# A change to a kernel

A Trainium2 kernel in raw Bass. Each change is traced through the code before it is run; then its result is given, and at the end why.

## The inputs

The reference program's inputs, by name, type and shape:

~~~text
L0_attn_x: float32 [2, 2048, 256]
L0_attn_Wq: float32 [256, 256]
L0_attn_Wk: float32 [256, 256]
L0_attn_Wv: float32 [256, 512]
L0_attn_Wg: float32 [256, 512]
L0_attn_Wgk1: float32 [256, 16]
L0_attn_Wgk2: float32 [16, 256]
L0_attn_bgk2: float32 [256]
L0_attn_Wo: float32 [512, 256]
L0_attn_g_norm_weight: float32 [128]
L0_ffn_Wr: float32 [256, 8]
L0_ffn_W1: float32 [8, 256, 384]
L0_ffn_W2: float32 [8, 384, 256]
L0_ffn_W3: float32 [8, 256, 384]
L1_attn_ln_gamma: float32 [256]
L1_attn_ln_beta: float32 [256]
L1_attn_W_in: float32 [256, 1024]
L1_attn_conv_w: float32 [512, 1, 4]
L1_attn_conv_b: float32 [512]
L1_attn_A_log: float32 [16]
L1_attn_B_mat: float32 [16, 512]
L1_attn_C_mat: float32 [512, 16]
L1_attn_D_vec: float32 [512]
L1_attn_Wd: float32 [512, 512]
L1_attn_bd: float32 [512]
L1_attn_W_out: float32 [512, 256]
L1_ffn_Wq: float32 [2048, 256]
L1_ffn_keys: float32 [8, 128, 2, 128]
L1_ffn_W_in: float32 [512, 256]
L1_ffn_W_out: float32 [256, 512]
L1_ffn_in_a: float32 [4096, 256]
L1_ffn_in_b: float32 [4096, 512]
L1_ffn_out_a: float32 [4096, 512]
L1_ffn_out_b: float32 [4096, 256]
L2_attn_W_ret: float32 [256, 256]
L2_attn_b_ret: float32 [256]
L2_attn_ln1_scale: float32 [256]
L2_attn_ln1_bias: float32 [256]
L2_attn_W1: float32 [256, 1024]
L2_attn_b1: float32 [1024]
L2_attn_W2: float32 [1024, 256]
L2_attn_b2: float32 [256]
L2_attn_ln2_scale: float32 [256]
L2_attn_ln2_bias: float32 [256]
L2_ffn_k0: bool [512, 1024]
L2_ffn_k1: bool [1024, 1024]
L2_ffn_k2: bool [1024, 256]
L2_ffn_s0: float32 []
L2_ffn_s1: float32 []
L2_ffn_s2: float32 []
L3_attn_q_proj_weight: float32 [256, 256]
L3_attn_k_proj_weight: float32 [256, 256]
L3_attn_v_proj_weight: float32 [256, 256]
L3_attn_o_proj_weight: float32 [256, 256]
L3_ffn_theta: float32 [256, 256]
L3_ffn_phi: float32 [256, 256]
L3_ffn_theta_noise: float32 [256, 256]
L3_ffn_phi_noise: float32 [256, 256]
~~~

## The kernel

This version passes the check below. Parts that the changes do not touch are left out, as marked.

~~~python
from contextlib import ExitStack
import concourse.bass as bass
from concourse import mybir
ALU = mybir.AluOpType
ACT = mybir.ActivationFunctionType
F32 = mybir.dt.float32
F32R = mybir.dt.float32r
BF16 = mybir.dt.bfloat16
U32 = mybir.dt.uint32
I32 = mybir.dt.int32
U8 = mybir.dt.uint8
AX = mybir.AxisListType
T = 4096
# ... lines 14 to 19 left out
class Step:
    def __init__(self, sem, by=1):
        self.sem, self.by, self.n, self.at, self.known = sem, by, 0, {}, False
    def tick(self, *key):
        self.n += self.by
        self.at[key] = self.n
        return self.sem, self.by
    def has(self, *key):
        if not self.known or any(isinstance(k, int) and k < 0 for k in key):
            return self.sem, self.at.get(key, 0) if self.known else 0
        return self.sem, self.at[key]
    def now(self):
        return self.sem, self.n
    def total(self):
        return self.sem, max(self.at.values(), default=0)
class Stage:
    def __init__(self, sem, name):
        self.pe, self.dve, self.act, self.pool = (Step(sem(f"{name}_{e}")) for e in ("pe", "dve", "act", "pool"))
# ... lines 38 to 41 left out
        self.tiles, self.slot, self.before, self.empty = tiles, {}, {}, {}
# ... lines 43 to 49 left out
        self.slot[key], self.before[key], self.last[i] = i, self.last[i], key
# ... lines 51 to 57 left out
    def tile(self, *key):
        return self.tiles[self.slot.get(key, 0)]
    def emptied(self, step, *key):
        if (step, key) not in self.empty.setdefault(key, []):
            self.empty[key].append((step, key))
        return step.tick(*key)
class Mute:
    def then_inc(self, *_):
        return self
# ... lines 67 to 75 left out
    def wait_ge(self, sem, value):
        if self.eng is not None and value > self.seen.get(id(sem), 0):
            self.seen[id(sem)] = value
            self.eng.wait_ge(sem, value)
# ... lines 80 to 124 left out
def build(nc, d, out):
    ctx = ExitStack()
    with ctx:
# ... lines 128 to 130 left out
            def sb(name, shape, dt=F32):
                return stack.enter_context(nc.sbuf_tensor(name, shape, dt))
# ... lines 133 to 143 left out
        sb = alloc(ctx)
        PAIR = [ctx.enter_context(nc.psum_tensor(f"ps{i}", [128, 2, 512], F32)) for i in range(4)]
        PS = [PAIR[i // 2][:, i % 2, :] for i in range(8)]
# ... lines 147 to 154 left out
        K = stage("const")
# ... lines 156 to 160 left out
        def both(t, n):
            return t[:, :, n * BW:(n + 1) * BW]
        def sp_start(sp):
            for n in range(0, NB, 2):
                sp.dma_start(both(xT, n), both(d["x"], n)).then_inc(*XIN[n].tick("x"))
        def act_start(act):
            for n in range(1, NB, 2):
                act.dma_start(both(xT, n), both(d["x"], n)).then_inc(*XIN[n].tick("x"))
        def pool_start(pool):
            pool.memset(ident[:, :], 0.0).then_inc(*K.pool.tick("ident0"))
            pool.wait_ge(*K.pool.has("ident0"))
            pool.affine_select(out=ident[:, :], in_=ident[:, :], compare_op=ALU.not_equal, fill=1.0, base=0,
                               pattern=[[-1, 128]], channel_multiplier=1).then_inc(*K.pool.tick("ident"))
# ... lines 174 to 188 left out
        def pe_norm(pe, S, ps, key, src, ready, sq, rs, by_log=False):
# ... lines 190 to 206 left out
            for c in range(4):
                m = chain(pe, p[:, c * 128:(c + 1) * 128], [(rs[:, 4 + c:5 + c].broadcast_to([128, 128]), ident[:, :])])
            m.then_inc(*S.pe.tick(*key, "bc"))
        def dve_norm(dve, S, ps, key, src, xa, xa_free, rs, scale_bias=None, dst=None, dst_free=(), by_log=False):
# ... lines 211 to 213 left out
            dve.tensor_tensor(xa, src, p[:, None, :].broadcast_to([128, 2, BW]), ALU.subtract).then_inc(
# ... lines 215 to 223 left out
            dve.tensor_tensor(xa, xa, p[:, None, :].broadcast_to([128, 2, BW]), ALU.mult).then_inc(
# ... lines 225 to 232 left out
        def act_norm(act, S, ps, key, xa, sq, sq_free, rs, rs_free, keep_var=None, log_set=None):
# ... lines 234 to 250 left out
        def in_turn(gens, beside=None):
            beside = beside or iter(())
            for n in range(NB + 2):
# ... lines 254 to 258 left out
                if n > 1:
                    for _ in gens[n - 2]:
                        pass
                    next(beside, None)
                    next(beside, None)
            for _ in beside:
                pass
        def each_turn(gens):
            for n in range(NB + 2):
# ... lines 268 to 271 left out
                if n > 1:
                    for _ in gens[n - 2]:
                        pass
                yield
        def norm_all(S, ps, sqs, ready, xn):
            def pe_all(pe, beside=None):
                in_turn([pe_norm(pe, S, ps, (n,), both(xT, n), ready(n), sqs[n % 4], rstd[n % 4]) for n in range(NB)],
                        beside)
            def dve_all(dve, beside=None):
                in_turn([dve_norm(dve, S, ps, (n,), both(xT, n), both(xn, n), [], rstd[n % 4]) for n in range(NB)],
                        beside)
            def act_all(act, beside=None):
                in_turn([act_norm(act, S, ps, (n,), both(xn, n), sqs[n % 4], [S.pe.has(n - 4, "var")], rstd[n % 4],
                                  [S.pe.has(n - 4, "bc")]) for n in range(NB)], beside)
            return pe_all, dve_all, act_all
        def layer_end(eng, *names):
            for name in names:
                for step in stages[name].steps():
                    eng.wait_ge(*step.total())
            eng.wait_ge(XT.sem, max([v for k, v in XT.at.items() if k[0] in names], default=0))
        def layer0():
            TILES = 2 * T // 128 + 7
            NC = T // 128
            NXS, NGY = 6, 8
            ph = ExitStack()
            sb = alloc(ph)
            xn = sb("xn0", [128, 2, T])
# ... lines 299 to 309 left out
            S_ = sb("S", [128, 2, 128])
            Ss = sb("Ss", [128, 4, 128])
            U2 = sb("U2", [128, 2, 128])
            exa, exb = ([sb(f"{n_}{i}", [128, BW]) for i in range(2)] for n_ in ("exa", "exb"))
# ... lines 314 to 316 left out
            ebm, ebe, eem = (sb(n_, [128, 2, 4]) for n_ in ("ebm", "ebe", "eem"))
# ... lines 318 to 323 left out
            ioti = sb("ioti", [128, 128], I32)
            pioi = sb("pioi", [128, 1], I32)
            iot = sb("iot", [128, 128])
            pio = sb("pio", [128, 1])
            lg = sb("lg", [128, NC, 8])
            m8 = sb("m8", [128, NC, 8])
            ix = sb("ix", [128, NC, 8], U32)
# ... lines 331 to 333 left out
            inc = sb("inc", [128, 8, NC])
            pos = sb("pos", [128, 8, NC])
            tl, tinc, tb = (sb(n_, [128, 8, 1]) for n_ in ("tl", "tinc", "tb"))
            posf = sb("posf", [128, 2, NC])
            posu = sb("posu", [128, 2, NC], U32)
            fcmp = sb("fcmp", [128, TILES, 8])
# ... lines 340 to 348 stand in the diff
                return moe_[:, at:at + n]
            xs = [part(i * 256, 256) for i in range(NXS)]
            ys = [part((NXS + i) * 256, 256) for i in range(3)]
            xsT = [part((NXS + 3 + i) * 256, 256).rearrange("p (a b) -> p a b", a=2) for i in range(2)]
            sil, hT = ([part((NXS + 5 + k) * 256 + i * 384, 384).rearrange("p (a b) -> p a b", a=3) for i in range(2)] for k in (0, 3))
            ph.close()
            Gy = [[FW[i // 4][:, (2 * (i % 4) + s) * 256:(2 * (i % 4) + s + 1) * 256] for s in range(2)] for i in range(NGY)]
            xtok = [FW[c // 9][:, (c % 9) * 256:(c % 9 + 1) * 256] for c in range(NC)]
            F1 = [f[:, 0:768].rearrange("p (k c) -> p k c", k=2) for f in FW]
# ... lines 358 to 364 stand in the diff
            qh, kh = [QK[:, i, :] for i in range(2)], [QK[:, 2 + i, :] for i in range(2)]
            cv, dv = ([t_[:, :].rearrange("p (c t) -> p c t", c=4) for t_ in ts] for ts in (exa, exb))
            W0, ROWS = load("w0"), load("rows")
            XSL, FWL = [load(f"xs{i}") for i in range(NXS)], [load(f"fw{i}") for i in range(4)]
            YSO, GYL = [load(f"ys{i}") for i in range(3)], [load(f"gy{i}") for i in range(2 * NGY)]
            LN, AT, FF = stage("ln0"), stage("gla"), stage("moe")
            psa, psf = banks(PS[0:4]), banks(PS[4:8])
            sqs = [part(i * 1024, 1024).rearrange("p (a b) -> p a b", a=2) for i in range(4)]
            names = ("ln0", "gla", "moe")
            def x_ln(n):
                return LN.dve.has(n, "bc")
# ... lines 376 to 385 stand in the diff
                        next(gen)
                        yield pace
                for _ in gen:
                    yield paces[-1][1]
            def weave_layer(attn, experts):
                marks = 2 * NC // HOT
                paces = ((NB + 2, NORM), (NC // 2, ROUTE), (1, PLACES), (marks, MARKS), (BEFORE, FIRST), (2 * TILES - 1, TILE), (1, LAST))
                for _ in on_clock((START, in_steps(attn, (1, 1.0))), (0.0, in_steps(experts, *paces))):
                    pass
            def sp(sp):
                for t_, n_ in ((Wr, "Wr"), (W1g, "Wgk1"), (Wq, "Wq"), (Wk, "Wk"), (Wv, "Wv"), (Wg, "Wg"), (Wo, "Wo")):
                    sp.dma_start(t_[:, :, :], d[n_]).then_inc(*W0.tick(n_))
                sp.dma_start(W2g[:, :], d["Wgk2"]).then_inc(*W0.tick("Wgk2"))
                sp.dma_start(vec[:, :], d["vec0"]).then_inc(*W0.tick("vec0"))
                for k in range(4):
                    c, e = 9 * k, min(9 * k + 9, NC)
# ... lines 402 to 410 stand in the diff
            def pe_attn(pe):
                def low(n):
                    p = psa.fill("g16", n)
                    pe.wait_ge(*x_ln(n))
                    pe.wait_all(psa.freed("g16", n))
                    chain(pe, p[0:16, :], [(W1g[:, k, :], blk(xn, k, n)) for k in range(2)]).then_inc(*AT.pe.tick("g16", n))
# ... lines 417 to 434 left out
                def within(n, c):
                    cs = slice(c * 128, (c + 1) * 128)
# ... lines 437 to 445 left out
                    for h in (0, 2, 1, 3):
                        hs = slice(64 * (h % 2), 64 * (h % 2) + 64)
# ... lines 448 to 459 left out
                def outputs(n, c):
                    cs = slice(c * 128, (c + 1) * 128)
# ... lines 462 to 474 left out
                def mean(n, i):
                    p = psa.fill("ms", n, i)
                    pe.wait_ge(*AT.act.has("sq", n, i))
                    pe.wait_all(psa.freed("ms", n, i))
                    pe.matmul(p[:, :], onesm[:, :], rms[i % 2][:, :], start=True, stop=True).then_inc(*AT.pe.tick("ms", n, i))
# ... lines 480 to 486 left out
                pe.wait_ge(*W0.total())
# ... lines 488 to 537 left out
            def pe_route(pe):
                pe.wait_ge(*W0.total())
                for c in range(0, NC, 2):
                    if c % 8 == 0:
# ... lines 542 to 544 left out
                        pe.wait_all(psf.freed("gate", c // 8))
                    p = psf.fill("rows", c)
                    pe.wait_ge(*x_ln(c // 4))
                    pe.wait_all(psf.freed("rows", c))
# ... lines 549 to 559 left out
            def pe_moe(pe):
# ... lines 561 to 566 left out
                pe.wait_all(psf.freed("rank"))
# ... lines 568 to 572 left out
                pe.wait_all(psf.freed("tok"))
# ... lines 574 to 583 left out
                def columns(i):
                    p = psf.fill("xT", i)
                    pe.wait_ge(*XSL[i % NXS].has(i))
                    pe.wait_all(psf.freed("xT", i))
# ... lines 588 to 590 left out
                def up(i):
                    pe.wait_ge(*FF.act.has("xT", i))
                    pe.wait_ge(*FWL[i % 4].has(i))
                    for F_, what in ((F1, "h"), (F3, "g")):
                        p = psf.fill(what, i)
                        pe.wait_all(psf.freed(what, i))
# ... lines 597 to 600 left out
                def down(i):
                    p = psf.fill("y", i)
                    pe.wait_ge(*FF.dve.has("g", i))
                    pe.wait_all(psf.freed("y", i))
# ... lines 605 to 616 left out
                for c in range(0, NC, 2):
                    p = psf.fill("moe", c)
                    pe.wait_all(psf.freed("moe", c))
                    for i in range(2):
                        pe.wait_ge(*FF.dve.has("both", c + i))
# ... lines 622 to 624 left out
                        q.then_inc(*FF.pe.tick("moe", c + i))
# ... lines 626 to 629 left out
            def dve_attn(dve):
# ... lines 631 to 639 left out
                def decays(n, j):
                    dve.wait_ge(*AT.dve.has("gk", n, j))
                    dve.wait_ge(*AT.act.has("ln", n, j))
                    dve.tensor_tensor(exb[j][:, :], exb[j][:, :], exa[j][:, :], ALU.subtract).then_inc(*AT.dve.tick("sub", n, j))
# ... lines 644 to 648 left out
                    dve.tensor_tensor(dv[j], cv[j], cv[j][:, :, 63:64].broadcast_to([128, 4, 128]), ALU.subtract).then_inc(
# ... lines 650 to 671 left out
                def within(n, c):
# ... lines 673 to 678 left out
                    for hh in range(2):
                        dve.tensor_tensor(at[c % 2][:, hh:4:2, :], psa.tile("a", n, c, hh)[:, 0:256].rearrange("p (h t) -> p h t", h=2),
                                          tri01[:, :, :].broadcast_to([128, 2, 128]), ALU.mult).then_inc(
# ... lines 682 to 759 left out
            def dve_route(dve):
                def own():
                    dve.wait_ge(*FF.dve.now())
                for g in range(NC // 8):
                    cs = range(8 * g, 8 * g + 8)
                    for _ in range(4):
                        yield
                    dve.wait_ge(*FF.pe.has("gate", g))
                    dve.tensor_copy(lg[:, 8 * g:8 * g + 8, :].rearrange("p a b -> p (a b)"), psf.tile("gate", g)[:, 0:64]).then_inc(
                        *psf.emptied(FF.dve, "gate", g))
# ... lines 770 to 777 left out
                dve.tensor_tensor(w8[:, 0, :], m8[:, :, 1], m8[:, :, 0], ALU.subtract).then_inc(*FF.dve.tick("w0"))
# ... lines 779 to 781 left out
                for s in range(2):
                    i = dve.tensor_tensor(oh[s][:, :, :], iot[:, 0:8, None].broadcast_to([128, 8, NC]),
                                          ixf[:, s:s + 1, :].broadcast_to([128, 8, NC]), ALU.is_equal)
# ... lines 785 to 793 left out
            def dve_places(dve):
                def own():
                    dve.wait_ge(*FF.dve.now())
                p = psf.tile("rank")
# ... lines 798 to 805 left out
                dve.scalar_tensor_tensor(out=pos[:, :, :], in0=iot[:, None, 0:NC].broadcast_to(wide), scalar=128.0,
                                         in1=inc[:, :, NC - 1:NC].broadcast_to(wide), op0=ALU.mult, op1=ALU.is_lt).then_inc(
# ... lines 808 to 813 left out
                dve.tensor_tensor(tb[:, :, :], tinc[:, :, :], tl[:, :, :], ALU.subtract)
                dve.tensor_tensor(fcmp[:, :, :], tinc[:, :, 0][:, None, :].broadcast_to([128, TILES, 8]),
                                  iot[:, 0:TILES, None].broadcast_to([128, TILES, 8]), ALU.is_le).then_inc(*FF.dve.tick("fcmp"))
                dve.tensor_tensor(pflat, iflat, counts, ALU.subtract).then_inc(*FF.dve.tick("pos0"))
                own()
                dve.tensor_tensor(pflat, pflat, rank, ALU.add).then_inc(*psf.emptied(FF.dve, "rank"))
                own()
                dve.scalar_tensor_tensor(out=pos[:, :, :], in0=tb[:, :, :].broadcast_to(wide), scalar=128.0, in1=pos[:, :, :],
# ... lines 822 to 831 left out
                dve.tensor_copy(posu[:, :, :], posf[:, :, :]).then_inc(*FF.dve.tick("posu"))
                dve.tensor_reduce(fe[:, :], fcmp[:, :, :], AX.X, ALU.add).then_inc(*FF.dve.tick("fe"))
                own()
                dve.tensor_scalar(fe[:, :], fe[:, :], 7.0, 128.0, ALU.min, ALU.mult).then_inc(*FF.dve.tick("fe8"))
                own()
                dve.tensor_scalar(fidx[:, :], fe[:, :], pio[:, 0:1], None, ALU.add).then_inc(*FF.dve.tick("fidx"))
                hi, lo, flat = phi[:, :, 0], plo[:, :, 0], posf[:, :, :].rearrange("p s c -> p (s c)")
                dve.tensor_scalar(hi, flat, 1 / 128, 63.5 / 128, ALU.mult, ALU.subtract).then_inc(*FF.dve.tick("hi0"))
                own()
                dve.tensor_scalar(hi, hi, 12582912.0, None, ALU.add).then_inc(*FF.dve.tick("hi1"))
                own()
                dve.tensor_scalar(hi, hi, 12582912.0, None, ALU.subtract).then_inc(*FF.dve.tick("phi"))
# ... lines 844 to 846 left out
            def dve_moe(dve):
                yield from each_turn([dve_norm(dve, LN, psf, (n,), both(xT, n), both(xn, n), [], rstd[n % 4], by_log=True)
# ... lines 849 to 852 left out
                for b in range(2 * NC // HOT):
                    ms = slice(b * HOT, (b + 1) * HOT)
                    dve.wait_ge(*FF.dve.has("plo"))
                    dve.wait_ge(*FF.pe.has("marks", b - 2))
                    dve.tensor_tensor(hi1[b % 2], iot[:, None, 0:TILES].broadcast_to([128, HOT, TILES]),
                                      phi[:, ms, :].broadcast_to([128, HOT, TILES]), ALU.is_equal).then_inc(*FF.dve.tick("hi", b))
                    dve.tensor_tensor(lo1[b % 2], iot[:, None, :].broadcast_to([128, HOT, 128]),
# ... lines 860 to 866 stand in the diff
                    dve.wait_ge(*FF.pe.has("y", i))
                    dve.tensor_copy(ys[i % 3][:, :], psf.tile("y", i)[:, 0:256]).then_inc(*psf.emptied(FF.dve, "y", i))
                for i in range(TILES):
                    dve.wait_ge(*FF.pe.has("y", i - 2))
                    dve.wait_ge(*FF.act.has("h", i))
                    dve.wait_ge(*FF.pe.has("g", i))
                    dve.tensor_tensor(hT[i % 2][:, :, :].rearrange("p a b -> p (a b)"),
                                      sil[i % 2][:, :, :].rearrange("p a b -> p (a b)"), psf.tile("g", i)[:, 0:384],
                                      ALU.mult).then_inc(*psf.emptied(FF.dve, "g", i), )
# ... lines 876 to 879 left out
                result(TILES - 1)
                yield from delay(AFTER)
                for c in range(0, NC, 2):
                    for i in range(2):
                        G0, G1 = Gy[(c + i) % NGY]
                        dve.wait_ge(*FF.dve.has("wb"))
                        dve.wait_ge(*GYL[2 * ((c + i) % NGY)].has(c + i))
# ... lines 887 to 889 left out
                        dve.wait_ge(*GYL[2 * ((c + i) % NGY) + 1].has(c + i))
                        dve.scalar_tensor_tensor(out=G0[:, :], in0=G1[:, :], scalar=w8[:, 3, c + i:c + i + 1], in1=G0[:, :],
                                                 op0=ALU.mult, op1=ALU.add).then_inc(*FF.dve.tick("both", c + i))
                    dve.wait_ge(*FF.pe.has("moe", c + 1))
                    dve.wait_ge(*x_before(c // 4))
                    ts = slice(c * 128, (c + 2) * 128)
                    dve.tensor_tensor(xT[:, :, ts], xT[:, :, ts], psf.tile("moe", c)[:, :].rearrange("p (m t) -> p m t", m=2),
                                      ALU.add).then_inc(*x_add(psf, c // 4, "moe", c))
                    yield
            def dve(dve):
                dve.memset(onef[:, :], 1.0)
                dve.memset(Ss[:, :, :], 0.0).then_inc(*AT.dve.tick("Ss0"))
                dve.wait_ge(*FF.pool.has("iota"))
# ... lines 903 to 908 stand in the diff
            def ln_exp(act):
                if table.get("now") != LN_EXP:
                    act.preload_act_table_set(LN_EXP)
                table["now"] = LN_EXP
            def act_attn(act):
                def decays(n, j):
                    act.wait_ge(*AT.dve.has("q", n - 1, j))
                    act.wait_ge(*W0.total())
# ... lines 917 to 953 left out
                def roots(n, h):
                    ln_exp(act)
                    for i in (h, h + 1):
                        act.wait_ge(*AT.pe.has("ms", n, i))
                        act.activation(rms[i % 2][:, :], psa.tile("ms", n, i)[:, :], ACT.Ln, bias=epsc[:, 0:1], scale=2.0
                                       ).then_inc(*psa.emptied(AT.act, "ms", n, i))
                    for i in (h, h + 1):
                        act.wait_ge(*AT.act.has("ms", n, i))
# ... lines 962 to 1006 left out
            def act_route(act):
                for c in range(0, NC, 2):
                    act.wait_ge(*FF.pe.has("rows", c))
                    p = psf.tile("rows", c)
                    for i in range(2):
                        a = act.activation(xtok[c + i], p[:, i * 256:(i + 1) * 256], ACT.Copy)
                    a.then_inc(*psf.emptied(FF.act, "rows", c))
# ... lines 1014 to 1017 left out
            def act_moe(act):
                yield from each_turn([act_norm(act, LN, psf, (n,), both(xn, n), sqs[n % 4], [LN.pe.has(n - 4, "var")], rstd[n % 4],
                                               [LN.pe.has(n - 4, "bc")], log_set=ln_exp) for n in range(NB)])
                yield from act_route(act)
                yield from delay(2 * NC // HOT + 1 + BEFORE)
                def columns(i):
                    act.wait_ge(*FF.pe.has("g", i - 2))
                    act.wait_ge(*FF.pe.has("xT", i))
                    act.activation(xsT[i % 2][:, :, :].rearrange("p a b -> p (a b)"), psf.tile("xT", i)[:, 0:256],
                                   ACT.Copy).then_inc(*psf.emptied(FF.act, "xT", i))
                columns(0)
                for i in range(TILES):
                    if i + 1 < TILES:
# ... lines 1031 to 1034 left out
                    act.activation(sil[i % 2][:, :, :].rearrange("p a b -> p (a b)"), psf.tile("h", i)[:, 0:384],
                                   ACT.Silu).then_inc(*psf.emptied(FF.act, "h", i))
                    yield
                    yield
                yield from delay(AFTER)
                for _ in range(0, NC, 2):
# ... lines 1041 to 1045 left out
            def pool_moe(pool):
                def weights(i):
                    pool.wait_ge(*FF.pe.has("y", i - 4))
                    pool.indirect_dma_start(out=FW[i % 4][:, :], out_offset=None, in_=d["F"],
                                            in_offset=bass.IndirectOffsetOnAxis(ap=fidx[:, i:i + 1], axis=0),
                                            bounds_check=1023, oob_is_err=False).then_inc(*FWL[i % 4].tick(i))
                def rows(i):
                    pool.wait_ge(*FF.pe.has("xT", i - NXS))
                    pool.indirect_dma_start(out=xs[i % NXS], out_offset=None, in_=XR,
# ... lines 1055 to 1063 stand in the diff
                for i in range(3):
                    weights(i)
# ... lines 1066 to 1097 stand in the diff
                pool.affine_select(out=tri01[:, :, :], in_=tri01[:, :, :], compare_op=ALU.is_ge, fill=0.0, base=0,
                                   pattern=[[0, 1], [1, 128]], channel_multiplier=-1).then_inc(*FF.pool.tick("tri"))
                pool.memset(tris[:, :], 1.0).then_inc(*FF.pool.tick("tris1"))
                pool.wait_ge(*FF.pool.has("tris1"))
                pool.affine_select(out=tris[:, :], in_=tris[:, :], compare_op=ALU.is_ge, fill=0.0, base=-1,
                                   pattern=[[1, 128]], channel_multiplier=-1).then_inc(*FF.pool.tick("tris"))
                pool.memset(resm[:, :, :], 1.0).then_inc(*FF.pool.tick("resm1"))
                pool.wait_ge(*FF.pool.has("resm1"))
                pool.memset(resm[:, :, 0:1], 0.0).then_inc(*FF.pool.tick("resm"))
                pool.memset(cres[:, :, :], 1.0).then_inc(*FF.pool.tick("cres1"))
# ... lines 1108 to 1117 stand in the diff
            ph = ExitStack()
            sb = alloc(ph)
            xn = sb("xn1", [128, 2, T])
            GA, GB = sb("gathA", [128, 8, 768]), sb("gathB", [128, 8, 768])
            Wi = sb("mWi", [128, 2, 1024])
# ... lines 1123 to 1141 left out
            mi = sb("mi", [128, 16, 8], U32)
            mif = sb("mif", [128, 16])
            idx = [sb(f"idx{i}", [128, 8], U32) for i in range(3)]
# ... lines 1145 to 1162 left out
            GAT = [[load(f"g{half}{h}") for h in range(8)] for half in range(2)]
# ... lines 1164 to 1172 left out
            def sp(sp):
                sp.dma_start(WqK, d["pWq"]).then_inc(*W1K.tick("pWq"))
                sp.dma_start(keys, d["keys"]).then_inc(*W1K.tick("keys"))
                for t_, n_ in ((Wi, "mWi"), (Wd, "mWd"), (Wu, "mWo"), (Bm, "mB"), (cw, "mcw")):
                    sp.dma_start(t_[:, :, :], d[n_]).then_inc(*W1M.tick(n_))
                for t_, n_ in ((Cm, "mC"), (Al, "mA"), (vec, "vec1")):
                    sp.dma_start(t_[:, :], d[n_]).then_inc(*W1M.tick(n_))
                for t_, n_ in ((Pi, "pWi"), (Po, "pWo")):
                    sp.dma_start(t_[:, :, :], d[n_]).then_inc(*W1P.tick(n_))
                layer_end(sp, *names)
            def act_moments(act, n):
                yield from act_norm(act, LN, psm, (n,), both(xn, n), sqs[n % 4], [LN.pe.has(n - 4, "var")], root[n], [],
                                    keep_var=vars_[:, 4 * n:4 * n + 4])
            def pe_keys(pe):
                for _ in range(10):
                    yield
                pe.wait_ge(*W1K.total())
# ... lines 1190 to 1198 left out
            def act_keys(act):
                for _ in range(10):
# ... lines 1201 to 1207 left out
            def no_keys():
                for _ in range(18):
# ... lines 1210 to 1214 left out
            class Slots:
                def __init__(self):
                    self.now = 0
                def to(self, slot):
                    while self.now < slot:
                        self.now += 1
                        yield
            def pe_mamba(pe):
                pe.wait_ge(*W1M.total())
# ... lines 1224 to 1230 left out
                for n in range(NB):
# ... lines 1232 to 1235 left out
                    for c in range(4):
                        m = pe.matmul(p[:, c * 128:(c + 1) * 128], again[:, 4 * n + c:4 * n + c + 1].broadcast_to([128, 128]),
# ... lines 1238 to 1303 left out
            def pe_peer(pe):
                for t in range(2):
                    yield from pe_route(pe, t)
                def first_half(t):
# ... lines 1308 to 1314 left out
                    pe.wait_ge(*W1P.total())
                    pe.wait_all(psk.freed("hid", t))
                    chain(pe, p[:, :], [(xn[:, k, ts], Pi[:, k, :]) for k in range(2)]).then_inc(*PR.pe.tick("hid", t))
                def finish(t):
# ... lines 1319 to 1321 left out
                    for m in range(2):
                        ms = slice(m * 128, (m + 1) * 128)
# ... lines 1324 to 1357 left out
            def dve_mamba(dve):
# ... lines 1359 to 1379 left out
                dve.wait_ge(*W1M.total())
# ... lines 1381 to 1642 left out
            def act(act):
# ... lines 1644 to 1646 left out
                act.wait_ge(*W1M.total())
# ... lines 1648 to 1652 left out
            def gather(pool, half, t, h):
                pool.indirect_dma_start(out=(GA, GB)[half][:, h, :], out_offset=None, in_=d[f"tab{half}"],
                                        in_offset=bass.IndirectOffsetOnAxis(ap=idx[t % 3][:, h:h + 1], axis=0),
                                        bounds_check=4095, oob_is_err=False).then_inc(*GAT[half][h].tick(t))
            def pool(pool):
                pool.wait_ge(*LN.pe.total())
                pool.wait_ge(*SW.pe.total())
# ... lines 1660 to 1670 left out
        def layer2():
# ... lines 1672 to 1686 left out
            both_ = sb("both", [128, BW])
# ... lines 1688 to 1739 left out
            def dve_mean(dve, S, key, src, xa_, free):
                dve.wait_all(free)
                dve.wait_ge(*S.pe.has(*key, "mu"))
                dve.tensor_tensor(xa_, src, psr.tile(*key, "mu")[:, None, :].broadcast_to([128, 2, BW]), ALU.subtract).then_inc(
# ... lines 1744 to 1747 left out
            def dve_scale(dve, S, key, xa_, sq):
                dve.wait_ge(*S.act.has(*key, "rstd"))
                dve.tensor_tensor(xa_, xa_, sq[:, 0:1, :].broadcast_to([128, 2, BW]), ALU.mult).then_inc(*S.dve.tick(*key, "bc"))
# ... lines 1751 to 1774 left out
            def dve_signs0(dve):
                dve.wait_ge(*WK0.total())
                for k in range(2):
                    dve.tensor_tensor(K0[:, k, :], raw0[:, k, :], raw0[:, 2 + k, :], ALU.subtract).then_inc(*SG.dve.tick("K0", k))
            def dve_signs1(dve, ks):
                dve.wait_ge(*WK1.total())
                for k in ks:
                    dve.tensor_scalar(K1[:, k, :], raw[:, k, :], 2.0, -1.0, ALU.mult, ALU.add).then_inc(*SG.dve.tick("K1", k))
            def dve_signs2(dve):
                dve.wait_ge(*WK2.total())
# ... lines 1785 to 1790 left out
            def pe_reten(pe):
                def sig(n):
                    for m in range(2):
                        ms = slice(m * 128, (m + 1) * 128)
                        p = psr.fill("sig", n, m)
                        pe.wait_ge(*W2R.total())
                        pe.wait_ge(*x_ln(n))
                        pe.wait_all(psr.freed("sig", n, m))
                        chain(pe, p[:, :], [(Wr[:, k, ms], xr(k, n)) for k in range(2)]).then_inc(*RT.pe.tick("sig", n, m))
                sig(0)
                for n in range(NB):
# ... lines 1802 to 1806 left out
                    for m in range(9):
                        yield from at.to(AT["f"] + m // 2)
                        if m < 8:
                            ms = slice(m * 128, (m + 1) * 128)
# ... lines 1811 to 1848 left out
            def pe_binary(pe):
                for n in range(NB):
                    for m in range(8):
                        ms = slice(m * 128, (m + 1) * 128)
# ... lines 1853 to 1856 left out
                        chain(pe, p[:, :], [q for k in range(2) for q in pairs(K0[:, k, ms], xa[:, 0, k, :], xa[:, 1, k, :])]).then_inc(
# ... lines 1858 to 1860 left out
                    for m in range(9):
                        if m < 8:
                            ms = slice(m * 128, (m + 1) * 128)
# ... lines 1864 to 1892 left out
            def dve_reten(dve):
# ... lines 1894 to 1911 left out
                dve.tensor_tensor(W1l[:, :, :].rearrange("p a b -> p (a b)"), W1_,
                                  W1h[:, :, :].rearrange("p a b -> p (a b)").bitcast(F32), ALU.subtract).then_inc(*RT.dve.tick("W1"))
                for n in range(NB):
# ... lines 1915 to 1920 left out
                    if n == 0:
                        dve.wait_ge(*RT.act.has("W2"))
                        dve.tensor_tensor(W2l[:, :, :].rearrange("p a b -> p (a b)"), W2_,
                                          W2h[:, :, :].rearrange("p a b -> p (a b)").bitcast(F32), ALU.subtract).then_inc(*RT.dve.tick("W2"))
# ... lines 1925 to 1933 left out
                    def low(k):
                        dve.wait_ge(*RT.dve.has("n1", n, "out", k))
                        dve.wait_ge(*RT.act.has("n1", n, "high", k))
                        dve.tensor_tensor(sql[:, k, :], h_[:, k, :], sqh[:, k, :].bitcast(F32), ALU.subtract).then_inc(
# ... lines 1938 to 1944 left out
                    for m in range(8):
                        yield from at.to(AT["fl"] + m // 2)
                        dve.wait_ge(*RT.act.has("f", n, m))
                        dve.tensor_tensor(fr[m % 2][:, 1, :], bh[:, m % 2, :], fr[m % 2][:, 0, :].bitcast(F32), ALU.subtract).then_inc(
# ... lines 1949 to 1973 left out
                    dve.tensor_tensor(both(xT, n), both(xT, n), h_, ALU.add).then_inc(*x_add(None, n, "reten", n))
# ... lines 1975 to 2026 left out
            def act_reten(act):
# ... lines 2028 to 2034 left out
                act.wait_ge(*W2R.total())
                sig(0)
                act.wait_ge(*W2U.total())
                act.activation(W1h[:, :, :].rearrange("p a b -> p (a b)"), W1_, ACT.Copy).then_inc(*RT.act.tick("W1"))
                act.wait_ge(*W2D.total())
# ... lines 2040 to 2104 left out
            def pool(pool):
                def split_x(n):
                    pool.wait_ge(*BN.dve.has("xa", n))
                    pool.tensor_tensor(xa[:, 1, :, :], xr2(n), xa[:, 0, :, :].bitcast(F32), ALU.subtract).then_inc(
                        *BN.pool.tick("xa", n))
                split_x(0)
                for n in range(NB):
                    for m in range(8):
                        pool.wait_ge(*RT.dve.has("W1"))
                        pool.wait_ge(*BN.act.has("f1", n, m))
                        pool.tensor_tensor(f1[:, 1, m, :], fa[:, m % 3, :], f1[:, 0, m, :].bitcast(F32), ALU.subtract).then_inc(
# ... lines 2116 to 2118 left out
                    for m in range(8):
                        pool.wait_ge(*BN.dve.has("f2", n, m))
                        pool.tensor_tensor(f2[m % 2][:, 1, :], fa[:, (m + 2) % 3, :], f2[m % 2][:, 0, :].bitcast(F32),
                                           ALU.subtract).then_inc(*BN.pool.tick("f2", n, m))
                layer_end(pool, *names)
            return {"pe": pe, "dve": dve, "act": act, "pool": pool, "sp": sp}
        def layer3():
# ... lines 2126 to 2145 left out
            ms = [sb(f"ms{i}", [16, 128], F32R) for i in range(2)]
# ... lines 2147 to 2157 left out
            LN, WT, PH, PP, MN = stage("ln3"), stage("weights"), stage("phase"), stage("prep"), stage("attn")
# ... lines 2159 to 2161 left out
            def sp(sp):
# ... lines 2163 to 2167 left out
                for i, n_ in enumerate(("theta", "theta_noise", "phi", "phi_noise")):
                    sp.dma_start(th4[i][:, :, :], d[n_]).then_inc(*W3T.tick(n_))
                def result(n):
                    sp.wait_ge(*XT.has("attn", 4 * (n // 4) + 3, n % 4, 1))
                    sp.dma_start(both(out, n), both(xT, n)).then_inc(*OUT.tick(n))
# ... lines 2173 to 2185 left out
                def shift(j, n):
                    sp.wait_ge(*PP.dve.has("max", j, n))
                    for pr in range(2):
                        for hh in range(2):
                            row = QS[j % 2][64 * hh + 48:64 * hh + 49, pr, n * BW:(n + 1) * BW].bitcast(F32)
                            sp.dma_start(row.rearrange("o (q p) -> o q p", q=4),
                                         ms[n % 2][8 * pr + 4 * hh:8 * pr + 4 * hh + 4, :].bitcast(F32)).then_inc(
# ... lines 2193 to 2202 left out
                sp.wait_ge(*OUT.total())
# ... lines 2204 to 2246 left out
            def pe_phase(pe):
                for n in range(NB):
                    for m in range(2):
                        ms = slice(m * 128, (m + 1) * 128)
                        for i in range(2):
# ... lines 2252 to 2255 left out
                            chain(pe, p[:, :], [(TR[i][:, k, ms], blk(xn, k, n)) for k in range(2)]).then_inc(
# ... lines 2257 to 2281 left out
            def pe_prep(pe, j, n):
                Q, K = QS[j % 2], KS[j % 2]
# ... lines 2284 to 2308 left out
            def pe_main(pe, j, n, tail, v):
                g = j % 4
                Q, K = QS[j % 2], KS[j % 2]
# ... lines 2312 to 2363 left out
            def pe(pe):
                pe.wait_ge(*W3A.total())
                pe.wait_ge(*W3O.total())
# ... lines 2367 to 2373 left out
            def dve_start(dve):
                dve.memset(WoP[:, :, :], 0.0).then_inc(*WT.dve.tick("WoP0"))
                dve.tensor_copy(selS[:, :, :], ident[:, :].rearrange("p (j c) -> p j c", j=4)[:, :, 16:17].broadcast_to([128, 4, 32]))
                dve.wait_ge(*W3A.total())
                dve.tensor_scalar(WQK[:, :, :, 0:64], WQK[:, :, :, 0:64], 0.25, None, ALU.mult).then_inc(*WT.dve.tick("quarter"))
            def dve_weights(dve):
                for _ in range(6):
                    yield
                dve.wait_ge(*W3T.total())
                for i, (a0, b0, off) in enumerate(((0, 1, 0.25), (2, 3, 0.0))):
# ... lines 2384 to 2395 left out
                    dve.tensor_tensor(t1, t1, kf[:, 0, :, :], ALU.subtract).then_inc(*WT.dve.tick("t2", i))
# ... lines 2397 to 2603 left out
            def pool_main(pool, j):
# ... lines 2605 to 2609 left out
                    pool.tensor_tensor(On[:, :], osb[:, :], inv[:, :], ALU.mult).then_inc(*MN.pool.tick("on", j, n))
                for n in range(NQ):
                    if n:
                        divide(*preceding(j, n))
                    for kt in range(4 * n, 4 * n + 4):
                        off = (kt - 4 * n) * 128
                        for pr in range(2):
                            P_ = Pb[2 * (kt % 2) + pr][:, :, off:off + 128]
                            pool.wait_ge(*MN.act.has("s2", j, n, kt, pr, 1))
                            pool.affine_select(out=P_, in_=P_, compare_op=ALU.is_ge, fill=0.0, base=0, pattern=[[0, 2], [1, 128]],
                                               channel_multiplier=-1).then_inc(*MN.pool.tick("causal", j, n, kt, pr))
# ... lines 2621 to 2624 left out
            def pool(pool):
                pool.memset(past[:, :], 0.0).then_inc(*WT.pool.tick("past0"))
                pool.wait_ge(*WT.pool.has("past0"))
                pool.affine_select(out=past[:, 384:512], in_=past[:, 384:512], compare_op=ALU.is_ge, fill=NEG, base=0,
                                   pattern=[[-1, 128]], channel_multiplier=1).then_inc(*WT.pool.tick("past"))
# ... lines 2630 to 2664 left out
        for ring in rings:
# ... lines 2666 to 2669 left out
        def _(eng):
            pe_program(tensor_engine(nc, eng))
        @block.vector
        def _(eng):
            dve_program(vector_engine(nc, eng))
        @block.scalar
        def _(eng):
            act_program(scalar_engine(nc, eng))
        @block.gpsimd
        def _(eng):
            pool_program(pool_engine(nc, eng))
        @block.sync
        def _(eng):
# ... lines 2683 to 2696 left out
        return c(np.concatenate(cols, axis=1))
# ... lines 2698 to 2753 left out
~~~

## The check

Each version is built for the chip and then run in the instruction-level simulator with its race detector on. The run must end, and the outputs must be finite and agree with the reference within bounds. A version can fail by a data race, a semaphore race, a deadlock, NaN or inf, wrong values, a read of memory that it has not written, or a refusal by the build. The simulator fills memory that was never written with NaN and refuses most reads of bytes that still belong to an earlier tile.

## Change 1, to the kernel above

~~~diff
--- before.py
+++ after.py
@@ -340,9 +340,10 @@
             fe = sb("fe", [128, TILES])
             fidx = sb("fidx", [128, TILES], U32)
             plo, phi = (sb(n_, [128, 2 * NC, 1]) for n_ in ("plo", "phi"))
-            idi = sb("idi", [128, NC], I32)
-            idt = sb("idt", [128, NC, 1])
-            tok = sb("tok", [128, TILES], U32)
+            idi = sb("idi", [128, 2 * NC], I32)
+            idt = sb("idt", [128, 2 * NC, 1])
+            spare = sb("spare", [128, 1])
+            tok, slot = (sb(n_, [128, TILES], U32) for n_ in ("tok", "slot"))
             FW = [sb(f"FW{i}", [128, 2304]) for i in range(4)]
             moe_ = sb("moe", [128, 256 * (NXS + 2 + 3 + 3 + 3)])
             def part(at, n):
@@ -358,7 +359,7 @@
             F3 = [f[:, 768:1536].rearrange("p (k c) -> p k c", k=2) for f in FW]
             F2 = [f[:, 1536:2304].rearrange("p (k c) -> p k c", k=3) for f in FW]
             XR = nc.dram_tensor("x_rows", (T, 256), F32).ap()
-            YS = nc.dram_tensor("ys_sorted", (TILES * 128, 256), F32).ap()
+            YS = nc.dram_tensor("ys_slots", (2 * T + 128, 256), F32).ap()
             HOT = 8
             lo1, hi1 = ([part(at + i * HOT * n, HOT * n).rearrange("p (a b) -> p a b", a=HOT) for i in range(2)]
                         for at, n in ((0, 128), (2 * HOT * 128, TILES)))
@@ -376,10 +377,10 @@
             def delay(n):
                 for _ in range(n):
                     yield
-            BEFORE, AFTER = 12, 20
+            BEFORE, AFTER = 12, 8
             def tokens(c):
                 return xn[:, :, c * 128:(c + 1) * 128]
-            START, NORM, ROUTE, PLACES, MARKS, FIRST, TILE, LAST = 5.2, 1.7, 1.2, 4.0, 1.6, 0.8, 0.63, 1.1
+            START, NORM, ROUTE, PLACES, MARKS, FIRST, TILE, LAST = 5.2, 1.2, 0.8, 4.0, 1.0, 0.8, 0.63, 0.8
             def in_steps(gen, *paces):
                 for n, pace in paces:
                     for _ in range(n):
@@ -402,9 +403,14 @@
                     sp.wait_ge(*FF.act.has("rows", (e - 1) // 2 * 2))
                     sp.dma_start(XR[c * 128:e * 128, :].rearrange("(c p) k -> p c k", p=128),
                                  FW[k][:, 0:(e - c) * 256].rearrange("p (c k) -> p c k", k=256)).then_inc(*ROWS.tick(k))
-                for i in range(TILES):
-                    sp.wait_ge(*FF.dve.has("y", i))
-                    sp.dma_start(YS[i * 128:(i + 1) * 128, :], ys[i % 3][:, :]).then_inc(*YSO[i % 3].tick(i))
+                for y in YSO:
+                    sp.wait_ge(*y.total())
+                for c in range(NC):
+                    sp.wait_ge(*FF.pe.has("moe", c - NGY))
+                    sp.wait_ge(*FF.dve.has("both", c - NGY))
+                    for s in range(2):
+                        at_ = s * T + c * 128
+                        sp.dma_start(Gy[c % NGY][s], YS[at_:at_ + 128, :]).then_inc(*GYL[2 * (c % NGY) + s].tick(c))
                 layer_end(sp, *names)
             def back(n, c, by):
                 return divmod(4 * n + c - by, 4)
@@ -860,7 +866,16 @@
                                       plo[:, ms, :].broadcast_to([128, HOT, 128]), ALU.is_equal).then_inc(*FF.dve.tick("marks", b))
                     yield
                 dve.wait_ge(*FF.pe.has("marks", 2 * NC // HOT - 1))
-                dve.tensor_copy(tok[:, :], psf.tile("tok")[:, 0:TILES]).then_inc(*psf.emptied(FF.dve, "tok"))
+                places = psf.tile("tok")[:, 0:TILES]
+                dve.tensor_scalar(fe[:, :], places, T + 0.5, float(T), ALU.is_gt, ALU.mult).then_inc(*FF.dve.tick("second"))
+                dve.tensor_scalar(fcmp[:, :, 0], places, 0.5, spare[:, 0:1], ALU.is_lt, ALU.mult).then_inc(*FF.dve.tick("none"))
+                dve.wait_ge(*FF.dve.has("second"))
+                dve.scalar_tensor_tensor(out=fe[:, :], in0=places, scalar=-1.0, in1=fe[:, :], op0=ALU.add, op1=ALU.subtract).then_inc(
+                    *FF.dve.tick("token"))
+                dve.wait_ge(*FF.dve.has("token"))
+                dve.tensor_scalar(tok[:, :], fe[:, :], 0.0, None, ALU.max).then_inc(*FF.dve.tick("tok"))
+                dve.scalar_tensor_tensor(out=slot[:, :], in0=places, scalar=-1.0, in1=fcmp[:, :, 0], op0=ALU.add, op1=ALU.add).then_inc(
+                    *psf.emptied(FF.dve, "tok"))
                 yield from delay(BEFORE)
                 def result(i):
                     dve.wait_ge(*YSO[i % 3].has(i - 3))
@@ -903,6 +918,8 @@
                 dve.tensor_copy(iot[:, :], ioti[:, :])
                 dve.tensor_copy(idt[:, :, 0], idi[:, :])
                 dve.tensor_copy(pio[:, :], pioi[:, :]).then_inc(*FF.dve.tick("iot"))
+                dve.wait_ge(*FF.dve.has("iot"))
+                dve.tensor_scalar(spare[:, :], pio[:, :], 2 * T + 1.0, None, ALU.add).then_inc(*FF.dve.tick("spare"))
                 weave_layer(dve_attn(dve), dve_moe(dve))
                 layer_end(dve, *names)
             table = {}
@@ -1055,9 +1072,9 @@
                                             in_offset=bass.IndirectOffsetOnAxis(ap=tok[:, i:i + 1], axis=0),
                                             bounds_check=T - 1, oob_is_err=False).then_inc(*XSL[i % NXS].tick(i))
                 for b in range(2 * NC // HOT):
-                    c = b * HOT % NC
+                    ms = slice(b * HOT, (b + 1) * HOT)
                     pool.wait_ge(*FF.dve.has("hi", b))
-                    pool.tensor_tensor(hi1[b % 2], hi1[b % 2], idt[:, c:c + HOT, :].broadcast_to([128, HOT, TILES]),
+                    pool.tensor_tensor(hi1[b % 2], hi1[b % 2], idt[:, ms, :].broadcast_to([128, HOT, TILES]),
                                        ALU.mult).then_inc(*FF.pool.tick("marks", b))
                 pool.wait_ge(*FF.dve.has("fidx"))
                 pool.wait_ge(*ROWS.total())
@@ -1066,32 +1083,20 @@
                 pool.wait_ge(*FF.dve.has("tok"))
                 for i in range(NXS - 1):
                     rows(i)
+                def scattered(i):
+                    pool.wait_ge(*FF.dve.has("y", i))
+                    pool.indirect_dma_start(out=YS, out_offset=bass.IndirectOffsetOnAxis(ap=slot[:, i:i + 1], axis=0),
+                                            in_=ys[i % 3], in_offset=None, bounds_check=2 * T + 127,
+                                            oob_is_err=False).then_inc(*YSO[i % 3].tick(i))
                 for i in range(TILES):
-                    yield
                     if i + NXS - 1 < TILES:
                         rows(i + NXS - 1)
                     if i + 3 < TILES:
                         weights(i + 3)
-                    yield
-                yield from delay(AFTER // 2)
-                for y in YSO:
-                    pool.wait_ge(*y.total())
-                def gathered(c):
-                    pool.wait_ge(*FF.pe.has("moe", c - NGY))
-                    pool.wait_ge(*FF.dve.has("both", c - NGY))
-                    for s in range(2):
-                        pool.indirect_dma_start(out=Gy[c % NGY][s], out_offset=None, in_=YS,
-                                                in_offset=bass.IndirectOffsetOnAxis(ap=posu[:, s, c:c + 1], axis=0),
-                                                bounds_check=TILES * 128 - 1, oob_is_err=False).then_inc(
-                            *GYL[2 * (c % NGY) + s].tick(c))
-                for c in range(NGY - 2):
-                    gathered(c)
-                yield from delay(AFTER - AFTER // 2)
-                for c in range(0, NC, 2):
-                    for i in range(2):
-                        if c + i + NGY - 2 < NC:
-                            gathered(c + i + NGY - 2)
-                    yield
+                    if i > 1:
+                        scattered(i - 2)
+                for i in range(TILES - 2, TILES):
+                    scattered(i)
             def pool(pool):
                 pool.memset(tri01[:, :, :], 1.0).then_inc(*FF.pool.tick("tri1"))
                 pool.wait_ge(*FF.pool.has("tri1"))
@@ -1108,10 +1113,9 @@
                 pool.wait_ge(*FF.pool.has("cres1"))
                 pool.memset(cres[:, :, 0:1], 0.0).then_inc(*FF.pool.tick("cres"))
                 pool.iota(ioti[:, :], pattern=[[1, 128]], base=0, channel_multiplier=0)
-                pool.iota(idi[:, :], pattern=[[128, NC]], base=0, channel_multiplier=1)
+                pool.iota(idi[:, :], pattern=[[128, 2 * NC]], base=1, channel_multiplier=1)
                 pool.iota(pioi[:, :], pattern=[[0, 1]], base=0, channel_multiplier=1).then_inc(*FF.pool.tick("iota"))
-                for _ in pool_moe(pool):
-                    pass
+                pool_moe(pool)
                 layer_end(pool, *names)
             return {"pe": pe, "dve": dve, "act": act, "pool": pool, "sp": sp}
         def layer1():
~~~

### Trace

1. Hunks in order.
- 340: `idi` and `idt` go from NC to 2*NC columns; `spare` [128,1] and `slot` [128,TILES] U32 are new.
- 358: `YS` becomes 2*T+128 = 8320 rows instead of TILES*128 = 9088.
- 376: `AFTER` 20 to 8, and shorter paces.
- 402: SP loses the stores of `ys` and gains waits on all `YSO` plus direct loads of `Gy` that tick `GYL`.
- 860: DVE derives `tok` and `slot` from PSUM tile "tok", with `fe` and `fcmp` as scratch.
- 903: DVE fills `spare`.
- 1055: Pool multiplies `hi1` by `idt[:, ms, :]`.
- 1066: Pool gains `scattered(i)`, an indirect write of `ys[i % 3]` to `YS` that ticks `YSO[i % 3]`, and loses the gathers and every yield.
- 1108: the iota gets base 1 and 2*NC columns; `pool_moe(pool)` is called plainly.

2. Is `pool_moe` still a generator, so that a plain call does nothing? The hunks delete both yields of the tile loop, both `yield from delay` lines and the last yield. The helpers `weights`, `rows` and `scattered` hold none. It is an ordinary function and its body runs.

3. Numbering. T=4096, NC=32, TILES=71. The iota gives 1 + 128*m + p for m=0..63, hence 1..8192. Position columns follow `"p s c -> p (s c)"`, so m = s*32+c and the value is 1 + s*4096 + c*128 + p. Batch 0 uses m 0..7, batch 4 uses 32..39 and batch 7 uses 56..63. The old `b * HOT % NC` merged both choices; now they differ. The copy into `idt` covers 64 columns and precedes the `iot` tick. The precision of the marks matmul rests on omitted lines; its printed operands are F32 views, and 8192 is exact in fp32.

4. Arithmetic on `places`.
- Value 1: second=0, token 0, slot 0.
- Value 4096: token 4095, slot 4095.
- Value 4097: 4097 > 4096.5, so second=4096, token 0, slot 4096.
- Value 8192: token 4095, slot 8191.
- Value 0 (empty place): token -1, raised to 0; `spare` = p+8193, so slot = 8192+p, at most 8319.

The bound `2 * T + 127` is 8319 and YS has 8320 rows. No access is out of bounds.

5. DVE hazards. `fe` is written by "second", and "token" waits on that. `fcmp[:, :, 0]` is written by "none", which ticks before "token", and `has("token")` precedes the read in `slot`. `tok` reads `fe` after the same wait. `spare` is written after waiting on "iot", many instructions earlier, and the `has("second")` count also covers it. Each operation has only one tensor input in PSUM, which the Trainium skill's PSUM page allows, and the outputs are in SBUF. The immediate and the [P,1] pointer are both legal scalar operands.

6. Key "tok" is ticked twice: once by `FF.dve.tick("tok")`, then by `psf.emptied(FF.dve, "tok")`. The second overwrites `at[("tok",)]` with the later count. Does Pool wait too early? The recorded value is the later one, covering both `tok` and `slot`. PE's reuse of the bank waits for that same later count, after all four PSUM reads. The suspicion closes.

7. Pool progress. At i=0: `rows(5)`, `weights(3)`. At i=2: `rows(7)` waits for xT 1, `weights(5)` for y 1, and `scattered(0)` for DVE y 0. At i=35: `rows(40)`, `weights(38)` waits for PE y 34, then `scattered(33)`. At i=70 only `scattered(68)` runs, then 69 and 70 follow. DVE's result(i) needs `YSO[i % 3].has(i - 3)`, from a scatter issued in Pool iteration i-1 behind `weights(i+2)`, which needs PE y(i-2). That comes before y(i), so no cycle appears.

8. `ys` reuse. Scatter 0 reads `ys[0]`; DVE result(3) waits for YSO[0] at 16 before rewriting it. Each YSO semaphore has one DMA in flight. `slot` is complete because DVE y(i) has a higher FF.dve count.

9. SP loads. All three YSO totals are awaited, so all 71 scatters have landed and every y matmul has read its FW buffer. Gy over FW is therefore safe. For c=0..7 the back waits are zero; for c=8 they require moe 0 and both 0; for c=31, moe 23 and both 23. The loads read rows s*4096+c*128 onward, matching step 3, and those rows are all written if every assignment has a place. GYL is now ticked by SP alone, with one load in flight per semaphore.

10. Pace changes. Yield counts use the same `AFTER` in the printed DVE and ACT programs. The expert additions come earlier against attention. `x_before` and the attention additions are in omitted lines, so that order cannot be settled here. The printed code shows no cycle.

11. SBUF growth is about 128+128+284 bytes plus `spare`. The total cannot be formed.

12. Do two scatters touch the same DRAM bytes? The old stores wrote disjoint rows i*128..i*128+127. Real assignments still have unique slots. Empty places do not: partition p of every tile uses row 8192+p, with no tile number in the formula. Within one DMA the rows are unique, which meets the DMA page's rule about repeated indices. Across DMAs they repeat.

13. Do such tiles occur close together? There are 8192 assignments, or 64 full tiles, and eight experts may add at most 7 more. 71 is the worst case. With 68 used, for example, tiles 68, 69 and 70 are wholly empty and each writes rows 8192..8319. A partly filled last tile of an expert also sends its tail there.

14. Is scatter 69 ordered before scatter 70? `scattered(70)` waits only for DVE y 70. That waits for YSO[1] from scatter 67. Scatter 69 ticks YSO[0], which nobody awaits until SP's totals. The same holds for 68 and 69. Both are on Pool's queue, but the Trainium skill's DMA page says two DMAs through one engine or queue are not ordered; only the completion semaphore orders them. These are unordered writes to the same DRAM rows.

15. Does it close because the rows are never read? SP reads only up to row 8191, so output values are unaffected. The write-write conflict remains, and the check counts a data race in DRAM as a failure. A detector taking a scatter's target as all of `YS` would meet it at scatters 0 and 1; one using real rows meets it at the padded tiles.

16. Weighing. Values, bounds, PSUM reuse, `ys` reuse and the SP loads hold. The fault is the shared spare rows, written by scatters up to three deep with no wait between them. Doubt remains over whether the detector orders DMAs of one queue or follows indirect rows, and over the omitted pacing lines. The forecast is a data race on `YS`.

Verdict before the run: it fails with a data race (chance of passing: 42 in 100).

### Result

The version failed with a data race.

~~~text
RaceCondition: Single-core race (core 0)
WRITE(ys_slots) without proper synchronization with prior op WRITE(ys_slots) that updates ys1_in to 368, but this WRITE only waited on ys1_in >= 352. Both are SDMA packets (numbered per (queue, engine) ring, over the whole run, in the order their producers registered them): prior is packet #209 on SWDGE queue 0 (qPoolDynamic) engine 8; current is packet #210 on SWDGE queue 0 (qPoolDynamic) engine 8: same ring (engine 8), but no packet from #209 up to (not including) #210 carries DMB or WB, and a bit on the later packet itself orders nothing before it. Remedy: DMB or WB on the earlier packet (o [cut]
Prior Instruction I-33249 :  PL DMACopy out=[dt.float32@ys_slots_set:[[256, 8320], [1, 256]]] in=[dt.float32@moe_set+1792:[[4352, 128], [1, 256]], dt.uint32@slot_set+67:[[71, 128], [1, 1]], R[Pool_val_8319_33247]] queue=qPoolDynamic mode=Copy oob_is_err=False cce_op=AluOpType.bypass single_packet=False ant_dge_precooked=False  update:S[ys1_in]+=16
Current Instruction I-33253 :  PL DMACopy out=[dt.float32@ys_slots_set:[[256, 8320], [1, 256]]] in=[dt.float32@moe_set+2048:[[4352, 128], [1, 256]], dt.uint32@slot_set+68:[[71, 128], [1, 1]], R[Pool_val_8319_33251]] queue=qPoolDynamic mode=Copy oob_is_err=False cce_op=AluOpType.bypass single_packet=False ant_dge_precooked=False  update:S[ys2_in]+=16
~~~

## Trying a fix

Steps 12 to 14 found it. The prior write uses `slot` column 67 and ticks `ys1_in` to 368. The current one, column 68, has seen only 352, tile 64's count. Both reach rows 8192+p. Each tile needs spare rows of its own, so `slot` must include the tile number.

~~~diff
--- before.py
+++ after.py
@@ -360,5 +360,5 @@
             F2 = [f[:, 1536:2304].rearrange("p (k c) -> p k c", k=3) for f in FW]
             XR = nc.dram_tensor("x_rows", (T, 256), F32).ap()
-            YS = nc.dram_tensor("ys_slots", (2 * T + 128, 256), F32).ap()
+            YS = nc.dram_tensor("ys_slots", (2 * T + TILES * 128, 256), F32).ap()
             HOT = 8
             lo1, hi1 = ([part(at + i * HOT * n, HOT * n).rearrange("p (a b) -> p a b", a=HOT) for i in range(2)]
@@ -868,6 +868,9 @@
                 dve.wait_ge(*FF.pe.has("marks", 2 * NC // HOT - 1))
                 places = psf.tile("tok")[:, 0:TILES]
+                dve.tensor_scalar(fcmp[:, :, 1], iot[:, 0:TILES], 128.0, spare[:, 0:1], ALU.mult, ALU.add).then_inc(*FF.dve.tick("spares"))
                 dve.tensor_scalar(fe[:, :], places, T + 0.5, float(T), ALU.is_gt, ALU.mult).then_inc(*FF.dve.tick("second"))
-                dve.tensor_scalar(fcmp[:, :, 0], places, 0.5, spare[:, 0:1], ALU.is_lt, ALU.mult).then_inc(*FF.dve.tick("none"))
+                dve.wait_ge(*FF.dve.has("spares"))
+                dve.scalar_tensor_tensor(out=fcmp[:, :, 0], in0=places, scalar=0.5, in1=fcmp[:, :, 1], op0=ALU.is_lt, op1=ALU.mult).then_inc(
+                    *FF.dve.tick("none"))
                 dve.wait_ge(*FF.dve.has("second"))
                 dve.scalar_tensor_tensor(out=fe[:, :], in0=places, scalar=-1.0, in1=fe[:, :], op0=ALU.add, op1=ALU.subtract).then_inc(
@@ -1087,5 +1090,5 @@
                     pool.wait_ge(*FF.dve.has("y", i))
                     pool.indirect_dma_start(out=YS, out_offset=bass.IndirectOffsetOnAxis(ap=slot[:, i:i + 1], axis=0),
-                                            in_=ys[i % 3], in_offset=None, bounds_check=2 * T + 127,
+                                            in_=ys[i % 3], in_offset=None, bounds_check=2 * T + TILES * 128 - 1,
                                             oob_is_err=False).then_inc(*YSO[i % 3].tick(i))
                 for i in range(TILES):
~~~

An empty place of tile i now goes to row 8192 + 128*i + p, at most 17279, the last row of `YS`; no two scatters share a row. The values are exact in fp32. `fcmp` is free after the `fe` reduction, so SBUF does not grow, and the new wait orders its write before its read. The remaining risk is a fault behind this one: SP's loads of `Gy` or the order of the additions to `xT` under the new paces. Chance of passing: 80 in 100.

The patched version passed the check.

The pass confirms that disjoint spare rows, without a new wait between scatters, cure the fault for the check; nothing was run on a chip. The cause's "Each tile needs spare rows of its own" is too strong: by the code three sets, chosen by i % 3, would do, since `result(i)` already waits for scatter i - 3. The patch keeps the overlap and gives up DRAM: `YS` has 17280 rows instead of 8320, and DVE gains one operation. A completion wait in `scattered` is another place to mend.

## Why change 1 failed

Two writes to the same DRAM bytes need an order between them. The Trainium skill's DMA page gives the rule: two DMAs through one engine and queue are not ordered for their writes, and the issuing engine is to wait on the first one's completion semaphore before it issues the second. Before the change no such wait was needed, because each tile's store went to its own 128 rows of `YS`.

On a chip. Only the checker objects to this; by the code and the pages no harm to the result on a chip follows (not run).

The trace in hindsight. The cause is the one reached; steps 12 to 14 decided it. One remark in step 5 is false: the `has("second")` wait does not cover `spare`, because the instruction that reads `spare`, the one ticking "none", is issued before that wait. The earlier `dve.wait_ge(*FF.dve.has("plo"))` in the marks loop, a later count on the same semaphore, covers it, so the conclusion of step 5 stands. Step 15 left open how the detector reads a scatter's target; a first report at tiles 67 and 68 rather than 0 and 1 points to real rows. Step 16's doubt about one queue is settled: the detector does not take a later write there as ordered after an earlier write. Step 10's doubt about pacing and step 3's about matmul precision rested on omitted lines; the patched version's pass shows that neither fails the check.

To carry over. When ordered stores become indirect scatters with a dump area for empty places, check whether different DMAs share dump rows and whether a completion wait separates them; buffer-reuse waits three transfers back leave neighbours unordered.
